# Second-batch layer-norm statistics moved from the vector engine to scalar-engine accumulators, with normalisation of its tiles spread over the first attention units

A Trainium2 kernel in raw Bass, reviewed for correctness before it was run.

## The reference

~~~python
import numpy as np
import jax
import jax.numpy as jnp
def _softmax(x, axis=-1):
    return jax.nn.softmax(x, axis=axis)
def _gelu(x):
    return jax.nn.gelu(x, approximate=True)
def _silu(x):
    return jax.nn.silu(x)
def _sigmoid(x):
    return jax.nn.sigmoid(x)
def _layernorm(x, axis=-1, eps=1e-05):
    m = jnp.mean(x, axis=axis, keepdims=True)
    v = jnp.var(x, axis=axis, keepdims=True)
    return (x - m) / jnp.sqrt(v + eps)
def _scatter_add(tgt, idx, src, axis=0):
    return tgt.at[idx].add(src)
def _segment_sum(src, seg, n):
    return jax.ops.segment_sum(src, seg, n)
kernel_name = 'mk_sandwich_d1_jaxref_r4_e679bc'
def setup_inputs(seed: int=0):
    np.random.seed(seed)
    _w = jnp.asarray
    def _L0_attn_setup():
        import jax, jax.numpy as jnp
        import numpy as np
        HIDDEN = 512
        N_HEADS = 16
        HEAD_DIM = HIDDEN // N_HEADS
        BATCH = 2
        SEQ = 512
        key = jax.random.key(seed)
        ks = jax.random.split(key, 9)
        std = HIDDEN ** (-0.5)
        inp = {'hidden_states': jax.random.normal(ks[0], (BATCH, SEQ, HIDDEN), dtype=jnp.float32), 'q_w': jax.random.normal(ks[1], (HIDDEN, HIDDEN), dtype=jnp.float32) * std, 'k_w': jax.random.normal(ks[2], (HIDDEN, HIDDEN), dtype=jnp.float32) * std, 'v_w': jax.random.normal(ks[3], (HIDDEN, HIDDEN), dtype=jnp.float32) * std, 'o_w': jax.random.normal(ks[4], (HIDDEN, HIDDEN), dtype=jnp.float32) * std, 'q_b': jnp.zeros((HIDDEN,), dtype=jnp.float32), 'k_b': jnp.zeros((HIDDEN,), dtype=jnp.float32), 'v_b': jnp.zeros((HIDDEN,), dtype=jnp.float32), 'o_b': jnp.zeros((HIDDEN,), dtype=jnp.float32)}
        return inp
    _L0_attn_in = _L0_attn_setup()
    def _L0_ffn_setup():
        import jax, jax.numpy as jnp
        import numpy as np
        HIDDEN = 512
        INTER = 2048
        BATCH, LOCAL_SEQ = (2, 1024)
        key = jax.random.key(seed)
        k1, k2, k3 = jax.random.split(key, 3)
        h_shard = jax.random.normal(k1, (BATCH, LOCAL_SEQ, HIDDEN), dtype=jnp.float32)
        w_gate_up = jax.random.normal(k2, (2 * INTER, HIDDEN), dtype=jnp.float32) * 0.02
        w_down = jax.random.normal(k3, (HIDDEN, INTER), dtype=jnp.float32) * 0.02
        return {'h_shard': h_shard, 'w_gate_up': w_gate_up, 'w_down': w_down}
    _L0_ffn_in = _L0_ffn_setup()
    _d = {'L0_attn_hidden_states': _L0_attn_in['hidden_states'], 'L0_attn_q_w': _L0_attn_in['q_w'], 'L0_attn_k_w': _L0_attn_in['k_w'], 'L0_attn_v_w': _L0_attn_in['v_w'], 'L0_attn_o_w': _L0_attn_in['o_w'], 'L0_attn_q_b': _L0_attn_in['q_b'], 'L0_attn_k_b': _L0_attn_in['k_b'], 'L0_attn_v_b': _L0_attn_in['v_b'], 'L0_attn_o_b': _L0_attn_in['o_b'], 'L0_ffn_w_gate_up': _L0_ffn_in['w_gate_up'], 'L0_ffn_w_down': _L0_ffn_in['w_down']}
    _x0 = _d['L0_attn_hidden_states']
    _d['L0_attn_hidden_states'] = jax.random.normal(jax.random.fold_in(jax.random.key(seed), 1), (2, 1024, 512), dtype=_x0.dtype)
    del _x0
    return _d
def reference(L0_attn_hidden_states, L0_attn_q_w, L0_attn_k_w, L0_attn_v_w, L0_attn_o_w, L0_attn_q_b, L0_attn_k_b, L0_attn_v_b, L0_attn_o_b, L0_ffn_w_gate_up, L0_ffn_w_down):
    def _L0_attn_ref(hidden_states, q_w, k_w, v_w, o_w, q_b, k_b, v_b, o_b):
        import jax, jax.numpy as jnp
        import numpy as np
        HIDDEN = 512
        N_HEADS = 16
        HEAD_DIM = HIDDEN // N_HEADS
        BATCH = 2
        SEQ = 512
        b, s, _ = hidden_states.shape
        def proj(w, bias):
            y = hidden_states @ w.T + bias
            return y.reshape(b, s, N_HEADS, HEAD_DIM).transpose(0, 2, 1, 3)
        q = proj(q_w, q_b)
        k = proj(k_w, k_b)
        v = proj(v_w, v_b)
        scale = 1.0 / jnp.sqrt(jnp.float32(HEAD_DIM))
        scores = jnp.einsum('bhqd,bhkd->bhqk', q, k) * scale
        qi = jnp.arange(s)[:, None]
        ki = jnp.arange(s)[None, :]
        scores = jnp.where(ki > qi, -jnp.inf, scores)
        attn = jax.nn.softmax(scores.astype(jnp.float32), axis=-1).astype(q.dtype)
        out = jnp.einsum('bhqk,bhkd->bhqd', attn, v)
        out = out.transpose(0, 2, 1, 3).reshape(b, s, HIDDEN)
        return out @ o_w.T + o_b
    def _L0_ffn_ref(h_shard, w_gate_up, w_down):
        import jax, jax.numpy as jnp
        import numpy as np
        HIDDEN = 512
        INTER = 2048
        BATCH, LOCAL_SEQ = (2, 1024)
        batch, local_seq, hidden = h_shard.shape
        gate_up = jnp.einsum('bsh,oh->bso', h_shard, w_gate_up)
        gate, up = jnp.split(gate_up, 2, axis=-1)
        h = jax.nn.silu(gate) * up
        out = jnp.einsum('bsi,hi->bsh', h, w_down)
        return out
    x = L0_attn_hidden_states
    x = x + _layernorm(_L0_attn_ref(_layernorm(x, axis=-1), L0_attn_q_w, L0_attn_k_w, L0_attn_v_w, L0_attn_o_w, L0_attn_q_b, L0_attn_k_b, L0_attn_v_b, L0_attn_o_b), axis=-1)
    x = x + _layernorm(_L0_ffn_ref(_layernorm(x, axis=-1), L0_ffn_w_gate_up, L0_ffn_w_down), axis=-1)
    return x
_drawn_inputs = setup_inputs
def setup_inputs(seed=0):
    import zlib
    import numpy as np
    out = dict(_drawn_inputs(seed))
    spreads = {'L0_attn_q_b': (0.0, 0.1),
     'L0_attn_k_b': (0.0, 0.1),
     'L0_attn_v_b': (0.0, 0.1),
     'L0_attn_o_b': (0.0, 0.1)}
    factors = {}
    for name, (base, spread) in spreads.items():
        noise = np.random.default_rng([zlib.crc32(name.encode()), seed]).standard_normal(out[name].shape)
        drawn = base * np.exp(spread * noise) if base else spread * noise
        out[name] = jnp.asarray(drawn.astype(out[name].dtype))
    for name, factor in factors.items():
        out[name] = (out[name] * factor).astype(out[name].dtype)
    return out
~~~

## The kernel before

This version passed the check below.

Parts that the change does not touch are left out, as marked.

~~~python
import concourse.bass as bass
from concourse import mybir
from contextlib import ExitStack
import numpy as np
F32 = mybir.dt.float32
F32R = mybir.dt.float32r
BF16 = mybir.dt.bfloat16
ALU = mybir.AluOpType
ACT = mybir.ActivationFunctionType
P = 128
BATCH, SEQ, HID = 2, 1024, 512
HEADS, HD = 16, 32
INTER = 2048
KT = HID // P
TT = SEQ // P
CH = 512
NCH = SEQ // CH
UNITS = HEADS // 2
QK_ROWS = 3 * HD
ROWS = QK_ROWS + 2
SCALE = float(1.0 / np.sqrt(np.float32(HD)))
MASKED = -1.0e30
EPS = 1e-5
RING = 4
X_SLOTS = 5
DMA = 16
CHUNKS = INTER // P
BLK = 512
BLOCKS = BATCH * SEQ // BLK
BT = BLK // P
GU = 2 * P
SETS = 2
BUSY = 2 * P
BUSY_AT_TILE = {**{_t: 7 for _t in range(1, TT)}, TT + 15: 3}
HALF = P * TT // SETS
SET = ((0, 3, 4, 7), (1, 2, 5, 6))
FOUR = (slice(0, 4, 3), slice(1, 3))
ROUNDS = [
# ... lines 39 to 48 left out
NR = len(ROUNDS)
assert all(sum(n for _, _, n in pieces) * P == CH for pieces in ROUNDS)
assert sum(n for pieces in ROUNDS for _, _, n in pieces) == TT * (TT + 1) // 2
DIAGONALS = [sum(kt == t for kt, t, _ in pieces) for pieces in ROUNDS]
FIRST = (0, 3)
LAST_OF_Q0, LAST_OF_K0 = 2, 6
EARLY_VALUES, LATE_VALUES = (0, 1, 3, 2, 4), (5, 6, 7, 8)
RINGED = [r for r in range(NR) if r not in FIRST]
P_SLOTS = 4
ADDED_AFTER = {0: 1, 1: 3, 3: 4, 4: 4, 2: 5, 5: 6, 6: 7, 7: 8, 8: 10}
NADD = 10
MAXES = [(0, 2, 1), (0, 3, 1), (1, 3, 1), (1, 2, 1), (1, 1, 1), (0, 0, 1), (0, 1, 1), (1, 0, 1),
         (1, 4, 2), (0, 5, 2), (1, 5, 2), (1, 6, 2), (0, 4, 2), (0, 6, 2), (0, 7, 2), (1, 7, 2)]
assert sorted(m[:2] for m in MAXES) == [(h, t) for h in range(2) for t in range(TT)]
MAX_OFF = [sum(m[2] for m in MAXES[:n]) for n in range(len(MAXES))]
BANKS_MAX = sum(m[2] for m in MAXES)
NEEDS_REST = TT
EARLY = 6
SPLIT_K = 2
STACK_DMAS = 6
ALL_UNITS = BATCH * UNITS
HI_OF_PARTS = (0, 4, 6)
LAG_X = 3
START = [("X", 0), ("X", 1), ("X", 2), ("X", 3), ("V", 0), ("X", 4), ("P", (0, 0)), ("X", 5), ("V", 1), ("X", 6), ("X", 7), ("V", 2),
         ("P", (0, 1)), ("M", 0), ("M", 1), ("M", 2), ("M", 3), ("V", 3), ("M", 4), ("M", 5), ("M", 6), ("M", 7), ("P", (1, 0)),
         ("V", 4), ("V", 5), ("M", 8), ("L", 0), ("M", 9), ("V", 6), ("V", 7), ("M", 10), ("L", 1), ("M", 11), ("M", 12), ("L", 2),
         ("M", 13), ("L", 3), ("M", 14), ("M", 15)]
def banks_of(kind, arg):
    if kind == "M":
        return MAXES[arg][2]
    return 0 if kind == "L" else 1 + arg[0] if kind == "P" else 1
START_AT = {item: sum(banks_of(*before) for before in START[:n]) for n, item in enumerate(START)}
START_USES = sum(banks_of(*item) for item in START)
assert all(START_AT[item] % RING + banks_of(*item) <= RING for item in START if item[0] == "M")
REST_STATS = {("X", TT - 1): (0, 1, 2), ("M", 7): (3, 4, 5), ("P", (1, 0)): (6, 7)}
REST_TILES = {1: (0, 1), 2: (2, 3), 3: (4, 5), 4: (6, 7)}
REST_AFTER = 8
FIRST_BANKS = MAX_OFF[EARLY]
SUM_BANKS = 2
V_STEPS = (-1, -1, -1, 2, 4, 6, 8, 9)
LAG_T = (3, 3)
EARLY_CHUNKS, PARKED = 4, 2
STD = 5
PAIR1 = CHUNKS + STD
ALL_GU = PAIR1 + CHUNKS
B_SEQ = [("D", 13), ("D", 14), ("D", 15), ("D", 5), ("G", 0), ("D", 6), ("D", 7), ("G", 1), ("D", 0), ("D", 8), ("G", 2), ("D", 1), ("D", 9),
         ("G", 3), ("D", 2), ("D", 10), ("G", 4), ("D", 3), ("D", 11), ("D", 12), ("W", 0), ("D", 4)]
B_DOWNS = [c for kind, c in B_SEQ if kind == "D"]
assert sorted(B_DOWNS) == list(range(CHUNKS))
PAIR_RING = ((4, 6, 5, 7), (0, 2, 1, 3))
OUT_BANKS = ((0, 1, 2, 3), PAIR_RING[0], (4, 5, 6, 7), PAIR_RING[1])
S1, S2, S3, S4 = range(4)
T1, T3, T2, T4 = range(4)
T_STEPS = 8
T_MADE = {T1: 3, T3: 5, T2: 6, T4: 8}
T_HI_AFTER = {("D", 1): (0,), ("D", 9): (1,), ("D", 2): (2,), ("D", 10): (3,)}
T_REST_AFTER = {("D", 1): (0,), ("D", 9): (1,), ("D", 2): (2,), ("D", 10): (3,)}
T_STEPS_AFTER = {("D", 5): (0,), ("D", 6): (1, 2), ("D", 7): (3,), ("D", 8): (4, 5, 6, 7)}
PER_PAIR, SUMS = 7, 7
B_SLOTS = 4
WHOLE = ((0, 0, KT), (1, 0, KT))
AFTER_TILE = {("O", 3): (1, WHOLE), ("T", 4): (2, WHOLE), ("T", 5): (3, ((0, 0, KT),)), ("T", 6): (3, ((1, 0, KT // 2),)),
              ("T", 7): (3, ((1, KT // 2, KT),))}
MID = [("V", t) for t, _s in enumerate(V_STEPS) if _s < 0]
END = []
# ... lines 114 to 121 left out
BEFORE_SUMS = 2
# ... lines 123 to 146 left out
USE_MID = use_body(UNITS) - SUM_BANKS - len(MID)
USE_END = use_of_sums(ALL_UNITS - 1) + 2
USES = USE_END + len(END)
assert use_body(0) % 2 == 0
def late_of(g, c):
    return 1 if g == 1 else 2 + NCH * (g - 2) + c
def use_of_p(g, c):
    return START_AT["P", (g, c)]
def use_of_xt(e):
# ... lines 156 to 165 left out
def ring_slot(g, r):
    return (len(RINGED) * g + RINGED.index(r)) % P_SLOTS
def ring_before(g, r):
    n = len(RINGED) * g + RINGED.index(r) - P_SLOTS
    return (n // len(RINGED), RINGED[n % len(RINGED)]) if n >= 0 else None
def used(g, r):
    return 2 * g + (1 if r in EARLY_VALUES else 2)
def added(g, r):
    return NADD * g + ADDED_AFTER[r]
NORMS = 3 * BATCH * TT
ROOTS = TT + 1 + BATCH * (TT + 1)
def paired(n):
    return STD <= n < CHUNKS or n >= PAIR1
def half_of(n):
    return 0 if n < CHUNKS else 1
def pair_of(n):
    return n - STD if n < CHUNKS else n - PAIR1 + CHUNKS - STD
def plain_of(n):
    return n if n < STD else n - CHUNKS + STD
# ... lines 185 to 192 left out
def build(nc, x, qk_w, v_w, o_w, v_b, o_b, gu_w, dn_w, x1_dram, out):
    ctx = ExitStack()
    with ctx:
        def sb(stack, name, shape, dt=F32):
            return stack.enter_context(nc.sbuf_tensor(name, shape, dt))
        def sem(name):
            return ctx.enter_context(nc.semaphore(name))
# ... lines 200 to 208 left out
        with att:
# ... lines 210 to 233 left out
            ones = sb(att, "ones", [P, HD])
            eps = sb(att, "eps", [P, 1])
            unused = sb(att, "unused", [P, 1])
            stats = sb(att, "stats", [P, BT, 6])
            mv = sb(att, "mv", [P, BT, 2])
            std = sb(att, "std", [P, BT])
            rstd = sb(att, "rstd", [P, BT])
            shift = sb(att, "shift", [P, BT])
            m_full = sb(att, "m_full", [P, TT, 2])
            inverse = sb(att, "inverse", [P, HALF // HD])
            qk_bias = sb(att, "qk_bias", [P, UNITS])
            rest_mv = sb(att, "rest_mv", [P, TT, 2])
            rest_std = sb(att, "rest_std", [P, TT])
            rest_rstd = sb(att, "rest_rstd", [P, TT])
            rest_shift = sb(att, "rest_shift", [P, TT])
        p_ring = (x_in[:, 0:2], x_in[:, 2:4], p_own[:, 0], p_own[:, 1])
        o_bias = p_own[:, 0, 0]
        vo_raw = attn.rearrange("p k (a n) -> p k a n", n=HID).rearrange("p (o k) a n -> p o (k a) n", o=2)
        m_rows = x_in[0:2 * 2 * TT, 4, P:2 * P]
        y, x1 = firsts[:, 0], firsts[:, 1]
        xn = p_sum.rearrange("p h (a n) -> p (h a) n", n=CH)[:, 0:2]
        ffn = ExitStack()
        with ffn:
            gu_lo = sb(ffn, "gu_lo", [P, 2, KT * GU], F32R)
            dn_raw = sb(ffn, "dn_raw", [P, 2, HID])
            dn_hi = sb(ffn, "dn_hi", [P, 2, HID], F32R)
            dn_lo = sb(ffn, "dn_lo", [P, 2, HID], F32R)
            silu = sb(ffn, "silu", [P, 2, BLK])
# ... lines 262 to 288 left out
        ps = ctx.enter_context(nc.psum_tensor("ps", [P, 8, CH], F32))
        ps_cols = ps.rearrange("p b c -> p (b c)")
        ST_BANK, ACC_BANK, LATE_BANK = RING, RING + 2, RING + 3
        G_BANK, U_BANK = 4, 6
# ... lines 293 to 304 left out
        T_WHOLE = {0: (T1, 0, 0), 1: (T3, 0, 1), 3: (T2, 1, 1), 6: (T4, 1, 0)}
        T_LESS = {2: (T1, T3, T1, 2), 4: (T3, T2, T3, 4), 5: (T2, T2, T1, 5), 7: (T4, T4, T2, 7)}
        def b_weights(buf, q):
            return buf.rearrange("p s n -> p (s n)")[:, (q + 2) % B_SLOTS * HID:((q + 2) % B_SLOTS + 1) * HID]
        consts_loaded = sem("consts_loaded")
        consts_made = sem("consts_made")
        x_loaded = [sem(f"x_loaded{s}") for s in range(X_SLOTS)]
        xn_ready = sem("xn_ready")
        rest_loaded = [sem(f"rest_loaded{t}") for t in range(TT)]
        rest_scaled = sem("rest_scaled")
        rest_normed = sem("rest_normed")
        y_ready = sem("y_ready")
        x1_ready = sem("x1_ready")
        x1_stored = [sem(f"x1_stored{s}") for s in range(2)]
        vo_loaded = [sem("vw_loaded"), sem("ow_loaded")]
        vo_hi_done = sem("vo_hi_done")
        vo_split = sem("vo_split")
        qk_loaded = sem("qk_loaded")
        qk_bias_loaded = sem("qk_bias_loaded")
# ... lines 324 to 389 left out
        def _(sp):
            def load_rest(t):
                sp.dma_start(rest_raw[:, 1, t, :], x[(TT + t) * P:(TT + t + 1) * P, :]).then_inc(rest_loaded[t], DMA)
            def load_x(n):
                before = n - X_SLOTS
# ... lines 395 to 402 left out
                sp.dma_start(x_in[:, n % X_SLOTS, :], src[e * P:(e + 1) * P, :]).then_inc(x_loaded[n % X_SLOTS], DMA)
            def load_qk(g):
                if g:
                    sp.wait_ge(qk_split, g)
# ... lines 407 to 447 left out
            for n in range(TT):
                load_x(n)
                if n == 2:
                    load_qk(0)
                    sp.dma_start(vo_raw[:, 0], v_w).then_inc(vo_loaded[0], DMA)
                elif n == 4:
                    sp.dma_start(v_bias[:, :], v_b.partition_broadcast(P)).then_inc(consts_loaded, DMA)
                    sp.dma_start(qk_bias[:, :], qk_w[:, :, KT * P:].rearrange("u p n -> p (u n)"), allow_slow_non_contiguous=True).then_inc(qk_bias_loaded, DMA)
            for t in range(TT // 2):
                load_rest(t)
            load_qk(1)
            sp.wait_ge(bank_free, use_of_p(0, 0) + 1)
            load_q(0, 0)
            load_k(0, 0)
            for t in range(TT // 2, TT):
                load_rest(t)
            load_qk(2)
            sp.wait_ge(bank_free, use_of_p(0, 1) + 1)
            load_k(0, 1)
            load_q(0, 1)
            sp.dma_start(vo_raw[:, 1], o_w).then_inc(vo_loaded[1], DMA)
            sp.wait_ge(bank_free, use_of_p(1, 0) + 1)
            load_q(1, 0)
            load_k(1, 0)
            load_qk(3)
            sp.wait_ge(late_free, late_of(1, 1))
            load_k(1, 1)
            load_q(1, 1)
            for b in range(BATCH):
                for u in range(UNITS):
                    body(b * UNITS + u)
                if b + 1 < BATCH:
                    residual(b, lambda t: None)
            def load_gu(n):
                if n >= 2:
# ... lines 483 to 554 left out
        def _(pool):
# ... lines 556 to 558 left out
            nc.gpsimd.memset(ones[:, :], 1.0).then_inc(pool_hi, 1)
            nc.gpsimd.memset(eps[:, :], EPS).then_inc(pool_hi, 1)
            pool.wait_ge(pool_hi, 5)
            nc.gpsimd.affine_select(out=ident[:, :], in_=ident[:, :], compare_op=ALU.not_equal, fill=1.0,
# ... lines 563 to 617 left out
            def dn_rest(m):
                s = m % 2
                pool.wait_ge(dn_hi_done, m + 1)
                nc.gpsimd.tensor_tensor(dn_lo[:, s], dn_raw[:, s], dn_hi[:, s].bitcast(F32), ALU.subtract).then_inc(dn_split, 1)
            def of_tokens(step):
                if step in T_WHOLE:
                    to, j, c = T_WHOLE[step]
# ... lines 625 to 656 left out
                pool.wait_ge(s_hi_done, c + 1)
                nc.gpsimd.tensor_tensor(gu_lo[:, s], s_raw.rearrange("p j k n -> p (j k n)"), gu_hi[:, s].bitcast(F32), ALU.subtract).then_inc(gu_split, 1)
            qk_rest(0)
            for n, (hi, lo) in enumerate(((vw_hi, vw_lo), (ow_hi, ow_lo))):
                for k in range(KT):
                    pool.wait_ge(vo_hi_done, n * KT + k + 1)
                    nc.gpsimd.tensor_tensor(lo[:, k, :], vo_raw[:, n, k, :], hi[:, k, :].bitcast(F32), ALU.subtract).then_inc(vo_split, 1)
                if n == 0:
                    qk_rest(1)
                    qk_rest(2)
            for b in range(BATCH):
                for u in range(UNITS):
                    g = b * UNITS + u
                    if b + 1 < BATCH and u >= UNITS - 2:
                        pool.wait_ge(late_full, late_of((b + 1) * UNITS - 1, 1))
                        split_attn(b, u - (UNITS - 2))
                    if g + 1 == ALL_UNITS:
                        gu_rest(0)
                        gu_rest(1)
# ... lines 676 to 764 left out
        def _(act):
            def root(norms, slot, tiles=1):
                act.wait_ge(var_ready, norms)
                nc.scalar.activation(std[:, slot:slot + tiles], mv[:, slot:slot + tiles, 1], ACT.Sqrt, bias=eps[:, :]).then_inc(std_ready, 1)
            def hi_of_xt(b, t, use):
                act.wait_ge(bank_full, use + 1)
                nc.scalar.activation(xt_hi[:, b, :, t * P:(t + 1) * P], ps[:, use % RING].rearrange("p (k c) -> p k c", k=KT),
                                     ACT.Copy).then_inc(xt_hi_ready, 1)
            def hi_of_proj(g, c, use=None):
                if use is None:
                    act.wait_ge(late_full, late_of(g, c))
                else:
                    act.wait_ge(bank_full, use + 1)
                bank = LATE_BANK if use is None else use % RING
                if g == 0 and c == 0:
                    act.wait_ge(qk_bias_loaded, DMA)
                if g >= 1:
                    act.wait_ge(q_loaded[(g - 1) % 2][c], DMA * STACK_DMAS * ((g - 1) // 2 + 1))
                    act.wait_ge(k_loaded[(g - 1) % 2][c], DMA * STACK_DMAS * ((g - 1) // 2 + 1))
                nc.scalar.activation(st_hi[:, c, :], ps[:, bank], ACT.Identity, bias=qk_bias[:, g % UNITS:g % UNITS + 1]).then_inc(st_hi_ready, 1)
            def hi_of_vo(n, hi, k):
                act.wait_ge(vo_loaded[n], DMA)
                nc.scalar.activation(hi[:, k, :], vo_raw[:, n, k, :], ACT.Copy).then_inc(vo_hi_done, 1)
            def normalise_rest(t):
                act.wait_ge(rest_scaled, 1)
                nc.scalar.activation(x_rest[:, 1, :, t * P:(t + 1) * P], rest_raw[:, 1, t, :].rearrange("p (k c) -> p k c", k=KT), ACT.Identity, bias=rest_shift[:, t:t + 1], scale=rest_rstd[:, t:t + 1]).then_inc(rest_normed, 1)
            def hi_of_qk(g):
                s = g % 2
                act.wait_ge(qk_loaded, DMA * (g + 1))
                if g == 2:
                    act.wait_ge(bank_full, use_of_p(0, 1) + 1)
                elif g >= 3:
                    act.wait_ge(late_full, late_of(g - 2, 1))
                nc.scalar.activation(qk_hi[:, s].rearrange("p k n -> p (k n)"), qk_raw[:, :], ACT.Copy).then_inc(qk_hi_done, 1)
            def exps(g, r):
                if r in FIRST:
# ... lines 801 to 810 left out
                for h in range(2):
                    act.wait_ge(score_full, scored(g, r, h))
                    nc.scalar.activation(to[:, h], ps[:, ST_BANK + h], ACT.Exp, scale=SCALE).then_inc(p_ready, 1)
            def copy_acc(g):
                act.wait_ge(p_used, 2 * (g + 1))
                if g:
                    act.wait_ge(bank_free, use_of_sums(g - 1) + SUM_BANKS)
                nc.scalar.activation(outs[:, :], ps[:, ACC_BANK], ACT.Copy).then_inc(acc_read, 1)
            def hi_of_attn(b, c):
                g = (b + 1) * UNITS - 1
# ... lines 821 to 825 left out
                cols = slice(c * CH, (c + 1) * CH)
                nc.scalar.activation(xt_hi[:, b, KT - 1, cols], attn[:, KT - 1, cols], ACT.Copy).then_inc(attn_hi_ready, 1)
            def hi_of_part(b, k):
                act.wait_ge(late_full, late_of((b + 1) * UNITS - 1, 1))
                act.wait_ge(bank_free, use_of_sums(b * UNITS + 2 * k + 1) + 2)
                nc.scalar.activation(xt_hi[:, b, k, :], attn[:, k, :], ACT.Copy).then_inc(attn_part_hi, 1)
            def load_maxima(g):
                act.wait_ge(m_copied, g + 1)
                to = q_stack[QK_ROWS:ROWS, g % 2].rearrange("p h (t n) -> p (h t) n", n=P)
                act.dma_start(to.bitcast(F32), m_rows).then_inc(m_loaded, DMA)
            def body(g):
# ... lines 837 to 842 left out
                for r in range(NR):
                    exps(g, r)
                    if r == 0 and projected:
                        hi_of_proj(g + 2, 0)
                    if r == 3:
                        for t in REST_TILES.get(g, ()):
                            hi_of_xt(1, t, use_of_rest(g, t))
                    if r == 4 and projected:
                        hi_of_proj(g + 2, 1)
                    if g + 2 == ALL_UNITS and r in HI_OF_PARTS:
                        hi_of_part(BATCH - 1, HI_OF_PARTS.index(r))
                if g % UNITS == UNITS - 1:
                    copy_acc(g)
            def residual(b, extra):
                lag = LAG_T[b]
                for t in range(TT + lag):
                    if t >= lag and (b + 1 < BATCH or t <= TT):
                        hi_of_xt(b, t - lag, use_of("T", b, t - lag))
                    if b + 1 == BATCH and t == TT:
                        hi_of_xt(b, t + 1 - lag, use_of("T", b, t + 1 - lag))
                    if t <= TT:
                        slots = range(0 if t < TT else 1, 2 if t else 1)
                        root((2 + 2 * b) * TT + min(2 * t + 1, 2 * TT), slots[0], len(slots))
                    extra(t)
            act.wait_ge(consts_made, 1)
            done = 0
            for e in range(TT + 2):
                if e < TT:
                    root(e + 1, e % 2)
                if e == 1:
                    hi_of_qk(0)
                elif e in (2, 3):
# ... lines 875 to 878 left out
                while e >= 2 and done < START.index(("M", 0)):
                    kind, t = START[done]
                    done += 1
                    if kind == "P":
                        hi_of_proj(*t, use_of_p(*t))
                    elif kind == "X":
                        hi_of_xt(0, t, use_of_xt(t))
                    if START[done][0] == "X":
                        break
            hi_of_qk(2)
            hi_of_proj(1, 0, use_of_p(1, 0))
            for k in range(KT):
                hi_of_vo(1, ow_hi, k)
            act.wait_ge(var_ready, 2 * TT)
            nc.scalar.activation(rest_std[:, :], rest_mv[:, :, 1], ACT.Sqrt, bias=eps[:, :]).then_inc(std_ready, 1)
            for t in range(TT):
                normalise_rest(t)
            hi_of_proj(1, 1)
            def weights_free(n):
                act.wait_ge(gu_loaded[n % 2], DMA * (n // 2 + 1))
                if n >= 2 and paired(n - 2):
                    act.wait_ge(pair_full, PER_PAIR * (pair_of(n - 2) + 1))
                elif n >= 2:
                    act.wait_ge(gu_full, 2 * plain_of(n - 2) + 2)
            def hi_of_gu(n):
                s = n % 2
                weights_free(n)
                nc.scalar.activation(gu_hi[:, s], gu_raw[:, s], ACT.Copy).then_inc(gu_hi_done, 1)
            def hi_of_dn(m):
                s = m % 2
                act.wait_ge(dn_loaded[s], DMA * (m // 2 + 1))
                if m >= 2:
                    act.wait_ge(down_done, m - 1)
                nc.scalar.activation(dn_hi[:, s], dn_raw[:, s], ACT.Copy).then_inc(dn_hi_done, 1)
            def silus(n):
                s = n % 2
# ... lines 915 to 919 left out
            def hi_of_tokens(pair, n):
                act.wait_ge(t_raw_made[pair], T_MADE[n])
                nc.scalar.activation(t_hi[:, n], (t_raw1 if pair else t_raw0)[:, n], ACT.Copy).then_inc(t_hi_done, 1)
            def put_by(n):
                for part, bank in enumerate((G_BANK, U_BANK)):
                    act.wait_ge(gu_full, 2 * n + part + 1)
                    nc.scalar.activation(park[:, n, part], ps[:, bank + n], ACT.Copy).then_inc(parked, 1)
            def first_chunks(t):
                if t == 4:
# ... lines 929 to 957 left out
            def norm(blk, t, src, dst=acc):
                to, of = (OUT_BANKS[blk][t] if where is ps else t for where in (dst, src))
                nc.scalar.activation(dst[:, to, :], src[:, of, :], ACT.Identity, bias=shift[:, t:t + 1], scale=rstd[:, t:t + 1]).then_inc(tile_normed, 1)
            def hi_of_pair(n):
                s = n % 2
                raw = gu_raw[:, s].rearrange("p (k a n) -> p k a n", a=2, n=P)
                weights_free(n)
                nc.scalar.activation(a_hi[:, s, 0:4], raw[:, :, 0], ACT.Copy).then_inc(a_hi_done, 1)
                nc.scalar.activation(a_hi[:, s, 4:6], raw[:, 2:4, 1], ACT.Copy).then_inc(a_hi_done, 1)
            def hi_of_sums(n):
                s, c = n % 2, pair_of(n)
                act.wait_ge(s_made, 4 * (c + 1))
                nc.scalar.activation(gu_hi[:, s], s_raw.rearrange("p j k n -> p (j k n)"), ACT.Copy).then_inc(s_hi_done, 1)
            def hi_of_weights(n):
                if paired(n):
                    hi_of_pair(n)
                    hi_of_sums(n)
                else:
                    hi_of_gu(n)
            def pair_chunk(n, norms=lambda: None):
                c = pair_of(n)
                ring = PAIR_RING[half_of(n)]
# ... lines 980 to 982 left out
                else:
                    act.wait_ge(pair_sum, SUMS * c - 2)
                nc.scalar.activation(p_first, ps[:, ring[0]], ACT.Copy).then_inc(first_copied, 1)
                norms()
                act.wait_ge(pair_sum, SUMS * c + 5)
# ... lines 988 to 997 left out
            def hi_of_b(q):
# ... lines 999 to 1001 left out
                else:
                    act.wait_ge(b_done, q - B_SLOTS + 1)
                nc.scalar.activation(b_weights(gu_hi, q), b_weights(gu_raw, q), ACT.Copy).then_inc(b_hi_done, 1)
            silus(2)
            hi_of_dn(2)
# ... lines 1007 to 1068 left out
        def _(vec):
            n_dve = [0]
            def step(ins):
                n_dve[0] += 1
                ins.then_inc(dve, 1)
                vec.wait_ge(dve, n_dve[0])
            def moments(src, slot):
                step(nc.vector.bn_stats(stats[:, slot, :], src))
                nc.vector.bn_aggr(mv[:, slot, :], stats[:, slot, :]).then_inc(var_ready, 1)
            def centred(dst, src, slot):
                return nc.vector.tensor_scalar(dst, src, mv[:, slot, 0:1], rstd[:, slot:slot + 1], ALU.subtract, ALU.mult)
            def normed(dst, src, n, slot):
                vec.wait_ge(std_ready, n + 1)
                step(nc.vector.reciprocal(rstd[:, slot:slot + 1], std[:, slot:slot + 1]))
                if n >= 2:
                    vec.wait_ge(bank_full, use_of_xt(n - 2) + 1)
                return centred(dst, src, slot)
            def moments_of_rest(t):
                vec.wait_ge(rest_loaded[t], DMA)
                step(nc.vector.bn_stats(stats[:, 2 + t % 2, :], rest_raw[:, 1, t, :]))
                nc.vector.bn_aggr(rest_mv[:, t, :], stats[:, 2 + t % 2, :]).then_inc(var_ready, 1)
            def scales_of_rest():
                vec.wait_ge(std_ready, TT + 1)
                step(nc.vector.reciprocal(rest_rstd[:, :], rest_std[:, :]))
                nc.vector.scalar_tensor_tensor(rest_shift[:, :], rest_mv[:, :, 0], -1.0, rest_rstd[:, :], ALU.mult, ALU.mult).then_inc(rest_scaled, 1)
            tiles_lo = [0]
            def lo_of_xt(b, t, use):
                tiles_lo[0] += 1
                vec.wait_ge(xt_hi_ready, tiles_lo[0])
                cols = slice(t * P, (t + 1) * P)
                nc.vector.tensor_tensor(xt_lo[:, b, :, cols], ps[:, use % RING].rearrange("p (k c) -> p k c", k=KT),
                                        xt_hi[:, b, :, cols].bitcast(F32), ALU.subtract).then_inc(bank_free, 1)
            def lo_of_proj(g, c, use=None, banks=1):
                vec.wait_ge(st_hi_ready, NCH * g + c + 1)
                bank, free = (LATE_BANK, late_free) if use is None else (use % RING, bank_free)
                nc.vector.scalar_tensor_tensor(st_lo[:, c, :], ps[:, bank], qk_bias[:, g % UNITS:g % UNITS + 1], st_hi[:, c, :].bitcast(F32),
                                               ALU.add, ALU.subtract).then_inc(free, banks)
# ... lines 1106 to 1119 left out
            def negated(g):
# ... lines 1121 to 1124 left out
                m = m_full.rearrange("p t h -> p h t")
                nc.vector.tensor_scalar(negative.bitcast(F32R), m, -1.0, None, ALU.mult).then_inc(dve_unit, 1)
                vec.wait_ge(dve_unit, g + 1)
                nc.vector.tensor_copy(m_hi, negative).then_inc(m_ready, 1)
                nc.vector.scalar_tensor_tensor(m_lo, m, -1.0, negative, ALU.mult, ALU.subtract).then_inc(m_ready, 1)
            def max_rows(g):
                use = use_of_rows(g)
# ... lines 1132 to 1186 left out
                nc.vector.tensor_tensor(xt_lo[:, b, KT - 1, cols], attn[:, KT - 1, cols], xt_hi[:, b, KT - 1, cols].bitcast(F32),
                                        ALU.subtract).then_inc(attn_last_split, 1)
            def lo_of_part(b, k):
                vec.wait_ge(attn_part_hi, k + 1)
                nc.vector.tensor_tensor(xt_lo[:, b, k, :], attn[:, k, :], xt_hi[:, b, k, :].bitcast(F32), ALU.subtract).then_inc(attn_split, 1)
            def body(g):
                ahead, projected = g + 1 < ALL_UNITS, g + 2 < ALL_UNITS
                negated(g)
                max_rows(g)
                if not ahead:
                    for k in range(1, KT - 1):
                        lo_of_part(BATCH - 1, k)
                if ahead:
                    maxima(g + 1, range(EARLY))
                if projected:
                    lo_of_proj(g + 2, 0)
                if not ahead:
                    vec.wait_ge(bank_full, use_of_sums(g - 1) + SUM_BANKS)
                    add_up(g, lambda: normalise(g - 1, None))
                elif has_sums(g):
                    normalise(g - 1, None)
                if ahead:
                    maxima(g + 1, range(EARLY, REST_AFTER))
                for t in REST_TILES.get(g, ()):
                    lo_of_xt(1, t, use_of_rest(g, t))
                if ahead:
# ... lines 1213 to 1219 left out
            def hidden(n):
# ... lines 1221 to 1225 left out
                if n < PARKED:
                    vec.wait_ge(parked, 2 * n + 2)
                nc.vector.tensor_tensor(h, up, silu[:, s, :], ALU.mult).then_inc(h_part, 1)
                vec.wait_ge(h_part, 2 * n + 1)
                if n >= 2:
# ... lines 1231 to 1234 left out
            def residual(b):
# ... lines 1236 to 1238 left out
                for t in range(TT + lag):
# ... lines 1240 to 1255 left out
                    if second:
                        vec.wait_ge(x1_ready, e1 + 1)
                        nc.vector.bn_stats(stats[:, 1, :], x1[:, e1 % 2, :]).then_inc(dve, 1)
                        n_dve[0] += 1
                        second_stats = n_dve[0]
                    if first:
                        vec.wait_ge(bank_free, use + 1)
                        nc.vector.bn_stats(stats[:, 0, :], y[:, e % 2, :]).then_inc(dve, 1)
                        n_dve[0] += 1
                    if second:
                        vec.wait_ge(dve, second_stats)
                        nc.vector.bn_aggr(mv[:, 1, :], stats[:, 1, :]).then_inc(var_ready, 1)
                    if first:
                        vec.wait_ge(dve, n_dve[0])
                        nc.vector.bn_aggr(mv[:, 0, :], stats[:, 0, :]).then_inc(var_ready, 1)
                    if t <= TT:
                        slots = slice(0 if first else 1, 2 if second else 1)
                        vec.wait_ge(std_ready, TT + 1 + b * (TT + 1) + t + 1)
                        step(nc.vector.reciprocal(rstd[:, slots], std[:, slots]))
                    if first:
# ... lines 1276 to 1279 left out
            for e in range(TT + LAG_X):
# ... lines 1281 to 1286 left out
                while e >= LAG_X and n < len(START):
# ... lines 1288 to 1292 left out
                        if t == 0:
                            vec.wait_ge(consts_loaded, DMA)
                        values(0, t)
                    elif kind == "P":
                        lo_of_proj(*t, use_of_p(*t), banks=1 + t[0])
                    elif kind == "M":
                        if t == 0:
                            vec.wait_ge(consts_made, 1)
                        maxima(0, (t,))
                    for rest in REST_STATS.get((kind, t), ()):
                        moments_of_rest(rest)
                        if rest == TT - 1:
                            scales_of_rest()
                    if n < len(START) and START[n][0] == "X":
                        break
            lo_of_proj(1, 1)
            for b in range(BATCH):
                g0 = b * UNITS
                if b:
                    vec.wait_ge(attn_split, (KT - 1) * b)
                for u in range(UNITS):
                    body(g0 + u)
                for t in range(BEFORE_SUMS if b + 1 < BATCH else 0):
                    values(b + 1, t)
                for c in range(NCH):
# ... lines 1318 to 1320 left out
            def invert(t, tiles=1):
                step(nc.vector.reciprocal(rstd[:, t:t + tiles], std[:, t:t + tiles]))
                for n in range(t, t + tiles):
                    done = nc.vector.tensor_scalar(shift[:, n:n + 1], mv[:, n, 0:1], rstd[:, n:n + 1], -1.0, ALU.mult, ALU.mult)
# ... lines 1325 to 1335 left out
            def pair_hidden(n):
# ... lines 1337 to 1353 left out
                vec.wait_ge(pair_silu, 2 * c + 1)
                nc.vector.tensor_tensor(ps[:, ring[2]], ps[:, ring[2]], silu[:, 0, :], ALU.mult).then_inc(h_part, 1)
                vec.wait_ge(h_part, 2 * n + 1)
                vec.wait_ge(down_done, down_of(n - 2) + 1)
# ... lines 1358 to 1362 left out
                vec.wait_ge(pair_silu, 2 * c + 2)
                nc.vector.tensor_tensor(ps[:, ring[3]], ps[:, ring[3]], w_sum[:, :], ALU.mult).then_inc(b_part, 1)
                vec.wait_ge(b_part, 2 * c + 1)
                h_b = of_b(pair, chunk_of(n), True)
                nc.vector.tensor_copy(h_b, ps[:, ring[3]]).then_inc(b_part, 1)
                vec.wait_ge(b_part, 2 * c + 2)
                nc.vector.tensor_tensor(of_b(pair, chunk_of(n), False), ps[:, ring[3]], h_b.bitcast(F32), ALU.subtract).then_inc(b_ready, 1)
            def of_tokens(step):
                if step in T_WHOLE:
                    to, j, c = T_WHOLE[step]
# ... lines 1373 to 1390 left out
            for kind, c in B_SEQ:
# ... lines 1392 to 1397 left out
                if (kind, c) == ("D", 7):
                    vec.wait_ge(std_ready, ROOTS + 1)
                    invert(0, BT)
                for turn in T_STEPS_AFTER.get((kind, c), ()):
# ... lines 1402 to 1406 left out
            for c in range(CHUNKS):
# ... lines 1408 to 1412 left out
                if c == 3:
                    vec.wait_ge(std_ready, ROOTS + 2)
                    invert(0, BT)
            take_over(2)
            moments_of(2, range(BT))
            vec.wait_ge(std_ready, ROOTS + 3)
            invert(0, BT)
            for s in range(2):
# ... lines 1421 to 1426 left out
            def inverted(t):
                vec.wait_ge(std_ready, ROOTS + BLOCKS + t)
                invert(t)
            for t in range(BT):
                vec.wait_ge(out_full, t + 1)
                moments(ps[:, OUT_BANKS[BLOCKS - 1][t]], t)
                if 1 <= t < last:
                    inverted(t - 1)
            vec.wait_ge(var_ready, NORMS + BT * BLOCKS)
            step(nc.vector.tensor_scalar(ps[:, OUT_BANKS[BLOCKS - 1][last]], ps[:, OUT_BANKS[BLOCKS - 1][last]], mv[:, last, 0:1], None, ALU.subtract))
            inverted(last - 1)
            vec.wait_ge(std_ready, ROOTS + BLOCKS + last)
            step(nc.vector.reciprocal(rstd[:, last:BT], std[:, last:BT]))
            nc.vector.scalar_tensor_tensor(acc[:, last, :], ps[:, OUT_BANKS[BLOCKS - 1][last]], rstd[:, last:BT], x1_of(last), ALU.mult, ALU.add).then_inc(last_ready, 1)
            vec.wait_ge(tile_normed, BT * BLOCKS - 1)
            nc.vector.tensor_tensor(acc[:, last - 1, :], ps[:, OUT_BANKS[BLOCKS - 1][last - 1]], x1_of(last - 1), ALU.add).then_inc(last_ready, 1)
        @block.tensor
        def _(pe):
# ... lines 1445 to 1462 left out
            def transpose_rest(t, use):
                pe.wait_ge(rest_normed, t + 1)
                bank = ring(use)
                for k in range(KT):
                    last = nc.tensor.transpose(bank[:, k * P:(k + 1) * P], x_rest[:, 1, k, t * P:(t + 1) * P], ident[:, :])
                last.then_inc(bank_full, 1)
            def tokens_by_weights(b, t, hi, lo, use):
# ... lines 1470 to 1473 left out
                last.then_inc(bank_full, 1)
            def project(g, c, ks=range(KT), use=None, banks=1):
                s, b = g % 2, g // UNITS
                if c == 0 and ks[0] == 0:
# ... lines 1478 to 1795 left out
def kernel(**inputs):
# ... lines 1797 to 1818 left out
    args = [nc.dram_tensor(k, v.shape, _mybir.dt.from_np(v.dtype), kind="ExternalInput").ap() for k, v in arrays.items()]
    x1 = nc.dram_tensor("x1_dram", (BATCH * SEQ, HID), _mybir.dt.float32, kind="Internal").ap()
    out = nc.dram_tensor("out", (BATCH * SEQ, HID), _mybir.dt.float32, kind="ExternalOutput").ap()
# ... lines 1822 to 1825 left out
~~~

## The change

The vector engine limits the start of the kernel, so the mean and variance of the eight second-batch tiles leave it. ScalarE takes the row sums with a Copy and the centred squares with a Square, both through `accum_out`; GpSimd turns the sums into negated means, and one Sqrt gives all eight deviations. VectorE keeps only one reciprocal and one product, done in unit 0. Each pair of tiles is normalised one unit before the transposes that need it, and the loads and projections of the start are reordered to fit.

~~~diff
--- before.py
+++ after.py
@@ -79,9 +79,8 @@
     return 0 if kind == "L" else 1 + arg[0] if kind == "P" else 1
 START_AT = {item: sum(banks_of(*before) for before in START[:n]) for n, item in enumerate(START)}
 START_USES = sum(banks_of(*item) for item in START)
 assert all(START_AT[item] % RING + banks_of(*item) <= RING for item in START if item[0] == "M")
-REST_STATS = {("X", TT - 1): (0, 1, 2), ("M", 7): (3, 4, 5), ("P", (1, 0)): (6, 7)}
 REST_TILES = {1: (0, 1), 2: (2, 3), 3: (4, 5), 4: (6, 7)}
 REST_AFTER = 8
 FIRST_BANKS = MAX_OFF[EARLY]
 SUM_BANKS = 2
@@ -171,9 +170,9 @@
 def used(g, r):
     return 2 * g + (1 if r in EARLY_VALUES else 2)
 def added(g, r):
     return NADD * g + ADDED_AFTER[r]
-NORMS = 3 * BATCH * TT
+NORMS = TT + 2 * BATCH * TT
 ROOTS = TT + 1 + BATCH * (TT + 1)
 def paired(n):
     return STD <= n < CHUNKS or n >= PAIR1
 def half_of(n):
@@ -241,9 +240,11 @@
             shift = sb(att, "shift", [P, BT])
             m_full = sb(att, "m_full", [P, TT, 2])
             inverse = sb(att, "inverse", [P, HALF // HD])
             qk_bias = sb(att, "qk_bias", [P, UNITS])
-            rest_mv = sb(att, "rest_mv", [P, TT, 2])
+            rest_sum = sb(att, "rest_sum", [P, TT])
+            rest_less = sb(att, "rest_less", [P, TT])
+            rest_square = sb(att, "rest_square", [P, TT])
             rest_std = sb(att, "rest_std", [P, TT])
             rest_rstd = sb(att, "rest_rstd", [P, TT])
             rest_shift = sb(att, "rest_shift", [P, TT])
         p_ring = (x_in[:, 0:2], x_in[:, 2:4], p_own[:, 0], p_own[:, 1])
@@ -310,8 +311,10 @@
         consts_made = sem("consts_made")
         x_loaded = [sem(f"x_loaded{s}") for s in range(X_SLOTS)]
         xn_ready = sem("xn_ready")
         rest_loaded = [sem(f"rest_loaded{t}") for t in range(TT)]
+        rest_summed = sem("rest_summed")
+        rest_centre = sem("rest_centre")
         rest_scaled = sem("rest_scaled")
         rest_normed = sem("rest_normed")
         y_ready = sem("y_ready")
         x1_ready = sem("x1_ready")
@@ -460,12 +463,12 @@
             load_q(0, 0)
             load_k(0, 0)
             for t in range(TT // 2, TT):
                 load_rest(t)
-            load_qk(2)
             sp.wait_ge(bank_free, use_of_p(0, 1) + 1)
             load_k(0, 1)
             load_q(0, 1)
+            load_qk(2)
             sp.dma_start(vo_raw[:, 1], o_w).then_inc(vo_loaded[1], DMA)
             sp.wait_ge(bank_free, use_of_p(1, 0) + 1)
             load_q(1, 0)
             load_k(1, 0)
@@ -662,8 +665,10 @@
                     pool.wait_ge(vo_hi_done, n * KT + k + 1)
                     nc.gpsimd.tensor_tensor(lo[:, k, :], vo_raw[:, n, k, :], hi[:, k, :].bitcast(F32), ALU.subtract).then_inc(vo_split, 1)
                 if n == 0:
                     qk_rest(1)
+                    pool.wait_ge(rest_summed, TT)
+                    nc.gpsimd.tensor_scalar(rest_less[:, :], rest_sum[:, :], -1.0 / HID, None, ALU.mult).then_inc(rest_centre, 1)
                     qk_rest(2)
             for b in range(BATCH):
                 for u in range(UNITS):
                     g = b * UNITS + u
@@ -784,11 +789,15 @@
                 nc.scalar.activation(st_hi[:, c, :], ps[:, bank], ACT.Identity, bias=qk_bias[:, g % UNITS:g % UNITS + 1]).then_inc(st_hi_ready, 1)
             def hi_of_vo(n, hi, k):
                 act.wait_ge(vo_loaded[n], DMA)
                 nc.scalar.activation(hi[:, k, :], vo_raw[:, n, k, :], ACT.Copy).then_inc(vo_hi_done, 1)
+            def rest_tile(t):
+                return x_rest[:, 1, :, t * P:(t + 1) * P]
+            def raw_tile(t):
+                return rest_raw[:, 1, t, :].rearrange("p (k c) -> p k c", k=KT)
             def normalise_rest(t):
                 act.wait_ge(rest_scaled, 1)
-                nc.scalar.activation(x_rest[:, 1, :, t * P:(t + 1) * P], rest_raw[:, 1, t, :].rearrange("p (k c) -> p k c", k=KT), ACT.Identity, bias=rest_shift[:, t:t + 1], scale=rest_rstd[:, t:t + 1]).then_inc(rest_normed, 1)
+                nc.scalar.activation(rest_tile(t), raw_tile(t), ACT.Identity, bias=rest_shift[:, t:t + 1], scale=rest_rstd[:, t:t + 1]).then_inc(rest_normed, 1)
             def hi_of_qk(g):
                 s = g % 2
                 act.wait_ge(qk_loaded, DMA * (g + 1))
                 if g == 2:
@@ -848,8 +857,11 @@
                         for t in REST_TILES.get(g, ()):
                             hi_of_xt(1, t, use_of_rest(g, t))
                     if r == 4 and projected:
                         hi_of_proj(g + 2, 1)
+                    if r == 5:
+                        for t in REST_TILES.get(g + 1, ()):
+                            normalise_rest(t)
                     if g + 2 == ALL_UNITS and r in HI_OF_PARTS:
                         hi_of_part(BATCH - 1, HI_OF_PARTS.index(r))
                 if g % UNITS == UNITS - 1:
                     copy_acc(g)
@@ -861,9 +873,9 @@
                     if b + 1 == BATCH and t == TT:
                         hi_of_xt(b, t + 1 - lag, use_of("T", b, t + 1 - lag))
                     if t <= TT:
                         slots = range(0 if t < TT else 1, 2 if t else 1)
-                        root((2 + 2 * b) * TT + min(2 * t + 1, 2 * TT), slots[0], len(slots))
+                        root((1 + 2 * b) * TT + min(2 * t + 1, 2 * TT), slots[0], len(slots))
                     extra(t)
             act.wait_ge(consts_made, 1)
             done = 0
             for e in range(TT + 2):
@@ -884,16 +896,21 @@
                     elif kind == "X":
                         hi_of_xt(0, t, use_of_xt(t))
                     if START[done][0] == "X":
                         break
+            for t in range(TT):
+                act.wait_ge(rest_loaded[t], DMA)
+                nc.scalar.activation(rest_tile(t), raw_tile(t), ACT.Copy, accum_out=rest_sum[:, t:t + 1]).then_inc(rest_summed, 1)
+            hi_of_proj(1, 0, use_of_p(1, 0))
             hi_of_qk(2)
-            hi_of_proj(1, 0, use_of_p(1, 0))
             for k in range(KT):
                 hi_of_vo(1, ow_hi, k)
-            act.wait_ge(var_ready, 2 * TT)
-            nc.scalar.activation(rest_std[:, :], rest_mv[:, :, 1], ACT.Sqrt, bias=eps[:, :]).then_inc(std_ready, 1)
+            act.wait_ge(rest_summed, TT)
+            act.wait_ge(rest_centre, 1)
             for t in range(TT):
-                normalise_rest(t)
+                nc.scalar.activation(rest_tile(t), raw_tile(t), ACT.Square, bias=rest_less[:, t:t + 1], accum_out=rest_square[:, t:t + 1]).then_inc(rest_summed, 1)
+            act.wait_ge(rest_summed, 2 * TT)
+            nc.scalar.activation(rest_std[:, :], rest_square[:, :], ACT.Sqrt, bias=eps[:, :], scale=1.0 / HID).then_inc(std_ready, 1)
             hi_of_proj(1, 1)
             def weights_free(n):
                 act.wait_ge(gu_loaded[n % 2], DMA * (n // 2 + 1))
                 if n >= 2 and paired(n - 2):
@@ -1082,16 +1099,12 @@
                 step(nc.vector.reciprocal(rstd[:, slot:slot + 1], std[:, slot:slot + 1]))
                 if n >= 2:
                     vec.wait_ge(bank_full, use_of_xt(n - 2) + 1)
                 return centred(dst, src, slot)
-            def moments_of_rest(t):
-                vec.wait_ge(rest_loaded[t], DMA)
-                step(nc.vector.bn_stats(stats[:, 2 + t % 2, :], rest_raw[:, 1, t, :]))
-                nc.vector.bn_aggr(rest_mv[:, t, :], stats[:, 2 + t % 2, :]).then_inc(var_ready, 1)
             def scales_of_rest():
                 vec.wait_ge(std_ready, TT + 1)
                 step(nc.vector.reciprocal(rest_rstd[:, :], rest_std[:, :]))
-                nc.vector.scalar_tensor_tensor(rest_shift[:, :], rest_mv[:, :, 0], -1.0, rest_rstd[:, :], ALU.mult, ALU.mult).then_inc(rest_scaled, 1)
+                nc.vector.tensor_tensor(rest_shift[:, :], rest_less[:, :], rest_rstd[:, :], ALU.mult).then_inc(rest_scaled, 1)
             tiles_lo = [0]
             def lo_of_xt(b, t, use):
                 tiles_lo[0] += 1
                 vec.wait_ge(xt_hi_ready, tiles_lo[0])
@@ -1192,8 +1205,10 @@
             def body(g):
                 ahead, projected = g + 1 < ALL_UNITS, g + 2 < ALL_UNITS
                 negated(g)
                 max_rows(g)
+                if g == 0:
+                    scales_of_rest()
                 if not ahead:
                     for k in range(1, KT - 1):
                         lo_of_part(BATCH - 1, k)
                 if ahead:
@@ -1298,15 +1313,12 @@
                     elif kind == "M":
                         if t == 0:
                             vec.wait_ge(consts_made, 1)
                         maxima(0, (t,))
-                    for rest in REST_STATS.get((kind, t), ()):
-                        moments_of_rest(rest)
-                        if rest == TT - 1:
-                            scales_of_rest()
+                    if (kind, t) == ("M", len(MAXES) - 2):
+                        lo_of_proj(1, 1)
                     if n < len(START) and START[n][0] == "X":
                         break
-            lo_of_proj(1, 1)
             for b in range(BATCH):
                 g0 = b * UNITS
                 if b:
                     vec.wait_ge(attn_split, (KT - 1) * b)
~~~

## The check

The check is the build for the chip, then a run in the instruction-level simulator with its race detector on. The run must end, and the outputs must be finite and agree with the reference within bounds. The ways it can end:

A. it passes
B. a data race: two accesses to the same memory (SBUF, PSUM or DRAM) that nothing orders, a PSUM bank conflict among them
C. a semaphore race: a wait that different increments can meet, or an increment or clear that is not ordered with a wait and can change what the wait sees
D. deadlock or hang: instructions wait on each other for ever, whether the build finds the cycle, the simulator stops, or the run times out
E. NaN or inf turns up in an output or on the way
F. wrong values: finite, but they differ from the reference by more than the check allows
G. a read of memory that was never written or still holds another tile's data, or an access out of bounds
H. the build refuses the kernel: no space, an operand or instruction that the hardware rules do not allow, or a check of the builder such as low-precision accumulation
I. the chip stops the program with an error

## The review, before the run

**Counts**
- `var_ready` loses the eight rest increments. `NORMS` becomes 8 + 32 = 40, and `root` in `residual` starts at `(1 + 2 * b) * TT`. These agree.
- `std_ready` still gets 8 roots plus one for the rest, so `vec.wait_ge(std_ready, TT + 1)` and `ROOTS` hold.
- `rest_summed` reaches 8 after the Copies and 16 after the Squares. The Squares wait for `rest_centre`, which Pool raises after its own wait for 8, so no wait can be met by the wrong increments.

**Order of the new statistics**
- `rest_sum`: ACT to Pool through `rest_summed`.
- `rest_less`: Pool to ACT through `rest_centre`, and to DVE through `std_ready`.
- `rest_square`: ACT waits for `2 * TT` before the Sqrt.
- Scratch writes to `rest_tile(t)`: Copy, Square and normalise are separated by the waits for 8 and 16.
- `rest_shift` and `rest_rstd`: `step` and then `rest_scaled`.

**Deadlock**
- Pool waits for the sums after `qk_rest(1)`, so `load_qk(2)` and PE's projection for unit 1 can proceed.
- The Copies need rest tiles 4 to 7. SP sends those after `use_of_p(0, 0)`, which ACT has already served.
- `lo_of_proj(1, 1)` on DVE after M14 needs late piece L3, which precedes M14 on PE. No cycle found.
- `normalise_rest` in unit g serves transposes of unit g + 1, so ACT is ahead of PE.

**Numerics**
Σ(x − mean)² / 512 is the two-pass variance. `Square` with bias −mean, and Sqrt with scale 1/HID and eps, are right. The shift −mean·rstd is right.

**Lifetime of `rest_raw`: least trusted**
- Before, all eight tiles were normalised before any unit started. Now tiles 2–3, 4–5 and 6–7 are read from `raw_tile(t)` in units 1, 2 and 3.
- The declaration is not shown. The indexing `rest_raw[:, 1, t, :]` means two batches of TT × HID = 4096 floats, exactly the size of `xt_hi` or `xt_lo` (KT × SEQ = 4096 per batch). `x_rest[:, 1, :, t * P:(t + 1) * P]` has the index form of the other.
- SBUF is close to full. The Trainium skill's SBUF page gives about 208 KiB usable per partition, and this kernel already puts `vo_raw` in `attn` and `m_rows` in `x_in`. Separate storage for the raw tiles is unlikely.
- Under that alias the layouts differ. Raw tile t is 512 consecutive floats from 512·t. A transposed tile t is four pieces of 128 at 1024·k + 128·t.
- The hi or lo of tile 0 therefore overwrites columns 0–127 of raw tiles 0, 2, 4 and 6. Tile 1 overwrites columns 128–255 of the same tiles.
- In unit 1 ACT runs `hi_of_xt(1, 0)` and `hi_of_xt(1, 1)` at r == 3, and DVE runs the matching `lo_of_xt`. Only at r == 5 does ACT call `normalise_rest(2)`.
- By then half of raw tile 2 would hold transposed values or residuals of tiles 0 and 1. Tiles 4 and 6 are damaged as well, and tiles 4 and 5 later damage odd raw tile 7. The statistics were taken earlier and stay right, so the result is finite but wrong keys, values and queries for batch 1.
- In the old order every raw read came before `hi_of_xt(1, 0)`, which runs on ACT.

**Race or wrong values**
If the raw tiles are in `xt_lo`, DVE's write and ACT's read are ordered only if PE waits on `bank_free` for the rest banks before the r = 5 scores. The rest tiles take two of four ring banks. M8 takes the other two, and M9 needs the rest banks back. With about three banks used per round, M9 probably precedes score 5, which would order the write before the read. If PE issues score 5 first, the race detector reports it instead. If the raw tiles are in `xt_hi`, writer and reader are both ACT.

Chances: A 22%, B 28%, C 2%, D 3%, E 1%, F 39%, G 2%, H 2%, I 1%.

Forecast: F.

## The result

The version read memory that it had not written, or went out of bounds.

~~~text
RuntimeError: Attempt to read data for sbuf tensor rest_raw (id: 7) accessed memory that's potentially conflicting with
  - xt_hi (line 196, 
~~~

## The repair

A later version passed the same check. Against the failing version:

~~~diff
--- before.py
+++ after.py
@@ -852,21 +852,20 @@
                 for r in range(NR):
                     exps(g, r)
                     if r == 0 and projected:
                         hi_of_proj(g + 2, 0)
                     if r == 3:
                         for t in REST_TILES.get(g, ()):
                             hi_of_xt(1, t, use_of_rest(g, t))
                     if r == 4 and projected:
                         hi_of_proj(g + 2, 1)
-                    if r == 5:
-                        for t in REST_TILES.get(g + 1, ()):
-                            normalise_rest(t)
+                    if g == 0 and r:
+                        normalise_rest(r - 1)
                     if g + 2 == ALL_UNITS and r in HI_OF_PARTS:
                         hi_of_part(BATCH - 1, HI_OF_PARTS.index(r))
                 if g % UNITS == UNITS - 1:
                     copy_acc(g)
             def residual(b, extra):
                 lag = LAG_T[b]
                 for t in range(TT + lag):
                     if t >= lag and (b + 1 < BATCH or t <= TT):
                         hi_of_xt(b, t - lag, use_of("T", b, t - lag))
~~~

## Why

**The fault.** `rest_raw` and `xt_hi` share SBUF bytes. The tool names the reader, `rest_raw`, and the tensor that now holds the bytes, `xt_hi`. The change delayed the last reads of `rest_raw` past the first writes of the batch-1 half of `xt_hi`.

The earlier version normalised all eight tiles on ScalarE before any attention unit:

- `for t in range(TT):` / `normalise_rest(t)`

It passed. The change left only the Copy and Square passes there and moved the real normalisation into `body(g)`:

- `if r == 5:`
- `for t in REST_TILES.get(g + 1, ()):`
- `normalise_rest(t)`

**Order on ScalarE**, with `REST_TILES = {1: (0, 1), 2: (2, 3), 3: (4, 5), 4: (6, 7)}`:

- Unit 0, r = 3: `REST_TILES.get(0, ())` is empty, so batch 1 of `xt_hi` is not written.
- Unit 0, r = 5: `normalise_rest(0)` and `normalise_rest(1)` read raw tiles 0 and 1, which are still intact.
- Unit 1, r = 3: `hi_of_xt(1, 0)` and `hi_of_xt(1, 1)` write `xt_hi[:, 1, :, 0:256]`.
- Unit 1, r = 5: `normalise_rest(2)` reads `rest_raw[:, 1, 2, :]`.

The last of these is the first raw read that follows a write of batch 1 of `xt_hi`.

**Arithmetic.** Suppose the two tensors start at the same address with 4096 floats per batch. The declarations are left out, but the indices fit this.

- Raw tile 2 is floats 1024 to 1535 of batch 1.
- `xt_hi` tiles 0 and 1 take floats 1024k to 1024k + 255 for k = 0 to 3.
- With k = 1 that is 1024 to 1279, the first half of raw tile 2.

The layouts differ, one contiguous per tile and the other in four pieces, so writing tiles 0 and 1 spoils the first halves of raw tiles 0, 2, 4 and 6. Raw tile 0 had been consumed, but tiles 2, 4 and 6 had not. The simulator refused this read of bytes that a different tensor had taken over, so it stopped there. It never reached the comparison of values.

**The repair.** The `r == 5` block goes. In its place stands:

- `if g == 0 and r:`
- `normalise_rest(r - 1)`

The 36 piece units at four per round make nine rounds, so r runs from 1 to 8 and tiles 0 to 7 are all normalised in unit 0. The first `hi_of_xt(1, …)` is in unit 1, later in ScalarE's own program. Every raw read again precedes every overwrite by `hi_of_xt(1, …)`.

This cures the fault; it does not merely silence the check. The work is still spread, one tile per round, but inside the window in which the raw data lives. `x_rest` is written earlier than before, and the transposes of unit 1 and later need it only after that.

The whole hunk belongs to the repair. The rest of the change is untouched in the version that passed: the `accum_out` statistics, the new semaphores, the reordered loads, and the earlier `lo_of_proj(1, 1)`. None of it caused the failure.

**Not settled.** The message is cut off after its first conflicting tensor, so others may follow. It prints no tile or trip; `normalise_rest(2)` in unit 1 follows from the code order. The base and extent of the overlap are not printed either.

## On a chip

Nothing shown suggests that a chip checks which tensor owns SBUF bytes, so the read would go through and take parts of `xt_hi` as raw tiles, giving finite but wrong batch-1 tokens. This rests on the ScalarE order in the code and the overlap in the tool message; not run.

## The review in hindsight

The review found the cause. It named `rest_raw` as least trusted, inferred the shared bytes from the index forms and sizes, and counted out that `hi_of_xt(1, 0)` at r == 3 of unit 1 comes before `normalise_rest(2)` at r == 5. It then chose F at 39% and gave G 2%.

The step that went wrong is "so the result is finite but wrong keys, values and queries for batch 1", with "If the raw tiles are in `xt_hi`, writer and reader are both ACT" as its close. That assumes the simulator lets the read through once the order is fixed. It would do so if `rest_raw` were a view of the same tensor, as `vo_raw` is of `attn`. If it is a separate tensor on the same bytes, the read is refused before any value is compared.

The declaration is left out, so the text could not decide between the two. The visible code did show that separate tensors can share space here: `with att:` closes before `ffn = ExitStack()` allocates again, while the engine programs come later. That should have moved much of F's weight to G.

## What to carry to other kernels

When a change moves a read later, find every tensor that shares the reader's bytes and its first write, and check which comes first and what orders the two. Where the two tensors have different layouts, compute which tiles a write covers: writing tile 0 of one can destroy parts of tiles 2, 4 and 6 of the other. A stale read through a separately allocated tensor can stop the simulator as a refused read, even where reader and writer are well ordered; the comparison of values is then not reached.
